# A change to a kernel

A Trainium2 kernel in raw Bass. Each change is traced through the code before it is run; then its result is given, and at the end why.

## The inputs

From the reference program:

~~~python
kernel_name = 'mk_adaln_ffn_d1_seqx_r4_8850f1'
_drawn_inputs = setup_inputs
def setup_inputs(seed: int=0):
    np.random.seed(seed)
    _w = jnp.asarray
    def _rec_inputs():
        import jax
        import jax.numpy as jnp
        _rk = jax.random.key(seed)
        x = -0.000125 + 0.9999 * jax.random.normal(jax.random.fold_in(_rk, 1), (64, 64, 256), jnp.float32)
        _lenS = 64 - jax.random.randint(jax.random.fold_in(_rk, 7), (64,), 0, max(1, 64 // 4) + 1, jnp.int32)
        _lenS2 = 64 - jax.random.randint(jax.random.fold_in(_rk, 8), (64,), 0, max(1, 64 // 4) + 1, jnp.int32)
        itok_B_0_30 = jax.random.randint(jax.random.fold_in(_rk, 11), (64,), 0, 31, jnp.int32)
        return (x, itok_B_0_30)
    x, itok_B_0_30 = _rec_inputs()
    def _L0_cond_setup():
        import jax, jax.numpy as jnp
        import numpy as np
        C, I, O = (32, 256, 256)
        B, T = (64, 128)
        key = jax.random.key(seed)
        kx, kc, kw, kb = jax.random.split(key, 4)
        x = jax.random.normal(kx, (B, T, I), dtype=jnp.float32)
        cat_ids = jax.random.randint(kc, (B,), 0, C)
        W = 0.02 * jax.random.normal(kw, (C, I, O), dtype=jnp.float32)
        b = jnp.zeros((C, O), dtype=jnp.float32)
        return {'x': x, 'cat_ids': cat_ids, 'W': W, 'b': b}
    _L0_cond_all = _L0_cond_setup()
    _L0_cond_in = {k: v for k, v in _L0_cond_all.items() if k in ('W', 'b')}
    del _L0_cond_all
    def _L0_ffn_setup():
        import jax, jax.numpy as jnp
        import numpy as np
        key = jax.random.key(seed)
        k1, k2, k3 = jax.random.split(key, 3)
        B, T, D, E = (4, 512, 256, 8)
        x = jax.random.normal(k1, (B, T, D), dtype=jnp.float32)
        gate_w = jax.random.normal(k2, (E, D), dtype=jnp.float32) * (1.0 / np.sqrt(D))
        bound = float(np.sqrt(6.0 / (D + D)))
        We = jax.random.uniform(k3, (E, D, D), dtype=jnp.float32, minval=-bound, maxval=bound)
        return {'x': x, 'gate_w': gate_w, 'We': We}
    _L0_ffn_all = _L0_ffn_setup()
    _L0_ffn_in = {k: v for k, v in _L0_ffn_all.items() if k in ('gate_w', 'We')}
    del _L0_ffn_all
    return {'x': x, 'itok_B_0_30': itok_B_0_30, 'L0_cond_W': _L0_cond_in['W'], 'L0_cond_b': _L0_cond_in['b'], 'L0_ffn_gate_w': _L0_ffn_in['gate_w'], 'L0_ffn_We': _L0_ffn_in['We']}
def setup_inputs(seed=0):
    import zlib
    import numpy as np
    out = dict(_drawn_inputs(seed))
    spreads = {'L0_cond_b': (0.0, 0.1)}
    factors = {}
    for name, (base, spread) in spreads.items():
        noise = np.random.default_rng([zlib.crc32(name.encode()), seed]).standard_normal(out[name].shape)
        drawn = base * np.exp(spread * noise) if base else spread * noise
        out[name] = jnp.asarray(drawn.astype(out[name].dtype))
    for name, factor in factors.items():
        out[name] = (out[name] * factor).astype(out[name].dtype)
    return out
~~~

## The kernel

This version passes the check below.

~~~python
from contextlib import ExitStack
import concourse.bass as bass
from concourse import mybir
F32 = mybir.dt.float32
F32R = mybir.dt.float32r
I32 = mybir.dt.int32
U32 = mybir.dt.uint32
ALU = mybir.AluOpType
ACT = mybir.ActivationFunctionType
P = 128
RING = 4
def build(nc, x, cat, W, bias, gate, We, out):
    B, T, D = x.shape
    C = W.shape[0]
    E = We.shape[0]
    K = D // P
    BT = P // T
    TILES = B * T // P
    BANKS = E // 2
    M = 2 * D
    assert K * P == D and BT * T == P and TILES % RING == 0 and M == 512
    x_t = x.rearrange("b t d -> (b t) d").rearrange("(n p) d -> n p d", p=P)
    out_t = out.rearrange("b t d -> (b t) d").rearrange("(n p) d -> n p d", p=P)
    ctx = ExitStack()
    with ctx:
        def sb(name, shape, dt=F32):
            return ctx.enter_context(nc.sbuf_tensor(name, shape, dt))
        def pb(name, shape, dt=F32):
            return ctx.enter_context(nc.psum_tensor(name, shape, dt))
        def sem(name):
            return ctx.enter_context(nc.semaphore(name))
        ident = sb("ident", [P, P])
        iota_e = sb("iota_e", [P, E])
        iota_c = sb("iota_c", [C, 1])
        cats = sb("cats", [1, B], I32)
        cats_all = sb("cats_all", [C, B], I32)
        cats_f = sb("cats_f", [C, B])
        onehot_c = sb("onehot_c", [C, B])
        bias_sb = sb("bias_sb", [C, D])
        bias_t = sb("bias_t", [P, K, B])
        gate_sb = sb("gate_sb", [E, D])
        gate_f = sb("gate_f", [P, K, E])
        gate_hl = sb("gate_hl", [P, K, 2, E], F32R)
        we_f = sb("we_f", [P, K, E * D])
        we_hi = sb("we_hi", [P, K, E * D], F32R)
        we_lo = sb("we_lo", [P, K, E * D], F32R)
        x_sb = sb("x_sb", [P, RING, D])
        w_sb = sb("w_sb", [P, RING, BT, K, D])
        w_hi = sb("w_hi", [P, 2, BT, K, D], F32R)
        w_lo = sb("w_lo", [P, 2, BT, K, D], F32R)
        xt = sb("xt", [P, 2, K, BT, 2, T], F32R)
        h_low = sb("h_low", [P, 2, K, BT, T])
        h_bias = sb("h_bias", [P, 2, K, BT, T])
        h_f = sb("h_f", [P, 2, K, BT, T])
        h_hi = sb("h_hi", [P, 2, K, P], F32R)
        h_lo = sb("h_lo", [P, 2, K, P], F32R)
        lg2 = sb("lg2", [P, 2, 2, E])
        lg = sb("lg", [P, 2, E])
        top = sb("top", [P, 2, 8])
        topi = sb("topi", [P, 2, 8], U32)
        topf = sb("topf", [P, 2, 2])
        ex = sb("ex", [P, 2, 1])
        den = sb("den", [P, 2, 1])
        w1 = sb("w1", [P, 2, 1])
        w2 = sb("w2", [P, 2, 1])
        wt1 = sb("wt1", [P, 2, E])
        wt2 = sb("wt2", [P, 2, E])
        wt = sb("wt", [P, 2, E])
        acc = sb("acc", [P, 2, 2, D])
        ps_turn = pb("ps_turn", [P, K, P])
        ps_cond = pb("ps_cond", [P, K, BT, 2, T])
        ps_gate = pb("ps_gate", [P, 512])
        ps_exp = [pb(f"ps_exp{j}", [P, M]) for j in range(BANKS)]
        small_in = sem("small_in")
        x_in = [sem(f"x_in{j}") for j in range(RING)]
        w_in = [sem(f"w_in{j}") for j in range(RING)]
        we_in = [sem(f"we_in{j}") for j in range(BANKS)]
        filled = sem("filled")
        ident_ok = sem("ident_ok")
        catsf_ok = sem("catsf_ok")
        onehot_ok = sem("onehot_ok")
        pre_pe = sem("pre_pe")
        pre_copied = sem("pre_copied")
        gatehi_ok = sem("gatehi_ok")
        gatelo_ok = sem("gatelo_ok")
        wehi_ok = sem("wehi_ok")
        welo_ok = sem("welo_ok")
        turned = sem("turned")
        xhi_ok = sem("xhi_ok")
        xlo_ok = sem("xlo_ok")
        whi_ok = sem("whi_ok")
        wlo_ok = sem("wlo_ok")
        conded = sem("conded")
        hlow_ok = sem("hlow_ok")
        hbias_ok = sem("hbias_ok")
        hf_ok = sem("hf_ok")
        hhi_ok = sem("hhi_ok")
        hlo_ok = sem("hlo_ok")
        gated = sem("gated")
        lg2_ok = sem("lg2_ok")
        lg_ok = sem("lg_ok")
        top_ok = sem("top_ok")
        topi_ok = sem("topi_ok")
        topf_ok = sem("topf_ok")
        ex_ok = sem("ex_ok")
        den_ok = sem("den_ok")
        w1_ok = sem("w1_ok")
        w2_ok = sem("w2_ok")
        wt12_ok = sem("wt12_ok")
        wt_ok = sem("wt_ok")
        banked = sem("banked")
        added = sem("added")
        stored = [sem(f"stored{j}") for j in range(2)]
        block = ctx.enter_context(nc.Block())
        def tiles(eng, step):
            for j in range(RING):
                step(j, j)
            with eng.Fori(1, TILES // RING - 1) as i:
                for j in range(RING):
                    step(i * RING + j, j)
            for j in range(RING):
                step(TILES - RING + j, j)
        def is_past(u, n):
            return not isinstance(u, int) or u >= n
        def is_within(u, n):
            return not isinstance(u, int) or u + n < TILES
        @block.sync
        def _(sp):
            sp.dma_start(cats[:], cat.rearrange("(a b) -> a b", a=1)).then_inc(small_in, 16)
            sp.dma_start(x_sb[:, 0, :], x_t[0]).then_inc(x_in[0], 16)
            sp.dma_start(x_sb[:, 1, :], x_t[1]).then_inc(x_in[1], 16)
            def load_w(u, j):
                for b in range(BT):
                    c = sp.value_load(cats[0:1, bass.ds(u * BT + b, 1)], min_val=0, max_val=C - 1)
                    sp.dma_start(w_sb[:, j, b], W[bass.ds(c, 1)].rearrange("a (k p) o -> p (a k) o", p=P)
                                 ).then_inc(w_in[j], 16)
            sp.wait_ge(small_in, 16 * 4)
            load_w(0, 0)
            load_w(1, 1)
            for n in range(BANKS):
                for e in (2 * n, 2 * n + 1):
                    sp.dma_start(we_f[:, :, e * D:(e + 1) * D], We[e].rearrange("(k p) m -> p k m", p=P)
                                 ).then_inc(we_in[n], 16)
                if n < 2:
                    sp.dma_start(x_sb[:, 2 + n, :], x_t[2 + n]).then_inc(x_in[2 + n], 16)
                    load_w(2 + n, 2 + n)
            def step(u, j):
                if is_within(u, RING):
                    sp.wait_ge(whi_ok, u + 1)
                    sp.wait_ge(wlo_ok, u + 1)
                    load_w(u + RING, j)
                sp.wait_ge(added, (u + 1) * E)
                sp.dma_start(out_t[bass.ds(u, 1)].rearrange("a p d -> p (a d)"), acc[:, j % 2, 1, :]
                             ).then_inc(stored[j % 2], 16)
                if is_within(u, RING):
                    sp.dma_start(x_sb[:, j, :], x_t[bass.ds(u + RING, 1)].rearrange("a p d -> p (a d)")
                                 ).then_inc(x_in[j], 16)
            tiles(sp, step)
            for j in range(2):
                sp.wait_ge(stored[j], 16 * TILES // 2)
        @block.gpsimd
        def _(pool):
            nc.gpsimd.memset(ident[:], 0.0).then_inc(filled, 1)
            nc.gpsimd.iota(iota_e[:], pattern=[[1, E]], base=0, channel_multiplier=0,
                           allow_small_or_imprecise_dtypes=True).then_inc(filled, 1)
            nc.gpsimd.iota(iota_c[:], pattern=[[0, 1]], base=0, channel_multiplier=1,
                           allow_small_or_imprecise_dtypes=True).then_inc(filled, 1)
            pool.wait_ge(filled, 3)
            nc.gpsimd.affine_select(out=ident[:], in_=ident[:], compare_op=ALU.not_equal, fill=1.0, base=0,
                                    pattern=[[-1, P]], channel_multiplier=1).then_inc(ident_ok, 1)
            def split_w(u, j):
                pool.wait_ge(whi_ok, u + 1)
                if is_past(u, 2):
                    pool.wait_ge(conded, u - 1)
                nc.gpsimd.tensor_tensor(w_lo[:, j % 2], w_sb[:, j], w_hi[:, j % 2].bitcast(F32),
                                        ALU.subtract).then_inc(wlo_ok, 1)
            def add_bias(u, j):
                pool.wait_ge(hlow_ok, u + 1)
                if not is_past(u, 1):
                    pool.wait_ge(pre_copied, 2)
                nc.gpsimd.tensor_tensor(h_bias[:, j % 2], h_low[:, j % 2],
                                        bias_t[:, :, bass.ds(u * BT, BT)].unsqueeze(3).to_broadcast([P, K, BT, T]),
                                        ALU.add).then_inc(hbias_ok, 1)
            def split_h(u, j):
                pool.wait_ge(hhi_ok, u + 1)
                if is_past(u, 2):
                    pool.wait_ge(banked, (u - 1) * BANKS)
                nc.gpsimd.tensor_tensor(h_lo[:, j % 2], h_f[:, j % 2].rearrange("p k b t -> p k (b t)"),
                                        h_hi[:, j % 2].bitcast(F32), ALU.subtract).then_inc(hlo_ok, 1)
            split_w(0, 0)
            split_w(1, 1)
            add_bias(0, 0)
            split_h(0, 0)
            def step(u, j):
                if is_within(u, 1):
                    add_bias(u + 1, (j + 1) % RING)
                    split_h(u + 1, (j + 1) % RING)
                if is_within(u, 2):
                    split_w(u + 2, (j + 2) % RING)
            tiles(pool, step)
        @block.scalar
        def _(act):
            act.dma_start(cats_all[:], cat.partition_broadcast(C)).then_inc(small_in, 16)
            act.dma_start(bias_sb[:], bias).then_inc(small_in, 16)
            act.dma_start(gate_sb[:], gate).then_inc(small_in, 16)
            def turn_hi(u, j):
                act.wait_ge(turned, u + 1)
                if is_past(u, 2):
                    act.wait_ge(conded, u - 1)
                nc.scalar.activation(xt[:, j % 2, :, :, 0, :], ps_turn[:].rearrange("p k (b t) -> p k b t", b=BT),
                                     ACT.Copy).then_inc(xhi_ok, 1)
            def w_high(u, j):
                act.wait_ge(w_in[j], (u // RING + 1) * 16 * BT if isinstance(u, int) else (u - j) * (16 * BT // RING) + 16 * BT)
                if is_past(u, 2):
                    act.wait_ge(conded, u - 1)
                    act.wait_ge(wlo_ok, u - 1)
                nc.scalar.activation(w_hi[:, j % 2], w_sb[:, j], ACT.Copy).then_inc(whi_ok, 1)
            def cond_low(u, j):
                act.wait_ge(conded, u + 1)
                if is_past(u, 2):
                    act.wait_ge(hbias_ok, u - 1)
                nc.scalar.activation(h_low[:, j % 2], ps_cond[:, :, :, 1, :], ACT.Copy).then_inc(hlow_ok, 1)
            def h_high(u, j):
                act.wait_ge(hf_ok, u + 1)
                if is_past(u, 2):
                    act.wait_ge(banked, (u - 1) * BANKS)
                    act.wait_ge(hlo_ok, u - 1)
                nc.scalar.activation(h_hi[:, j % 2], h_f[:, j % 2].rearrange("p k b t -> p k (b t)"),
                                     ACT.Copy).then_inc(hhi_ok, 1)
            act.wait_ge(pre_pe, 1)
            nc.scalar.activation(gate_f[:], ps_gate[:, 0:K * E].rearrange("p (k e) -> p k e", k=K),
                                 ACT.Copy).then_inc(pre_copied, 1)
            act.wait_ge(pre_copied, 1)
            nc.scalar.activation(gate_hl[:, :, 0, :], gate_f[:], ACT.Copy).then_inc(gatehi_ok, 1)
            turn_hi(0, 0)
            w_high(0, 0)
            act.wait_ge(pre_pe, 2)
            nc.scalar.activation(bias_t[:], ps_exp[0][:, 0:K * B].rearrange("p (k b) -> p k b", k=K),
                                 ACT.Copy).then_inc(pre_copied, 1)
            turn_hi(1, 1)
            w_high(1, 1)
            cond_low(0, 0)
            h_high(0, 0)
            for n in range(BANKS):
                act.wait_ge(we_in[n], 32)
                nc.scalar.activation(we_hi[:, :, n * M:(n + 1) * M], we_f[:, :, n * M:(n + 1) * M],
                                     ACT.Copy).then_inc(wehi_ok, 1)
            def step(u, j):
                act.wait_ge(gated, u + 1)
                if is_past(u, 2):
                    act.wait_ge(lg_ok, u - 1)
                nc.scalar.activation(lg2[:, j % 2], ps_gate[:, 0:2 * E].rearrange("p (s e) -> p s e", s=2),
                                     ACT.Copy).then_inc(lg2_ok, 1)
                if is_within(u, 1):
                    cond_low(u + 1, (j + 1) % RING)
                act.wait_ge(top_ok, u + 1)
                if is_past(u, 2):
                    act.wait_ge(w2_ok, u - 1)
                nc.scalar.activation(ex[:, j % 2], top[:, j % 2, 0:1], ACT.Exp, bias=top[:, j % 2, 1:2],
                                     scale=-1.0).then_inc(ex_ok, 1)
                if is_within(u, 2):
                    turn_hi(u + 2, (j + 2) % RING)
                if is_within(u, 1):
                    h_high(u + 1, (j + 1) % RING)
                if is_within(u, 2):
                    w_high(u + 2, (j + 2) % RING)
            tiles(act, step)
        @block.vector
        def _(dve):
            dve.wait_ge(small_in, 16 * 4)
            nc.vector.tensor_copy(cats_f[:], cats_all[:]).then_inc(catsf_ok, 1)
            dve.wait_ge(catsf_ok, 1)
            dve.wait_ge(filled, 3)
            nc.vector.tensor_scalar(onehot_c[:], cats_f[:], iota_c[:, 0:1], None, ALU.is_equal).then_inc(onehot_ok, 1)
            dve.wait_ge(gatehi_ok, 1)
            nc.vector.tensor_tensor(gate_hl[:, :, 1, :], gate_f[:], gate_hl[:, :, 0, :].bitcast(F32),
                                    ALU.subtract).then_inc(gatelo_ok, 1)
            def turn_lo(u, j):
                dve.wait_ge(xhi_ok, u + 1)
                nc.vector.tensor_tensor(xt[:, j % 2, :, :, 1, :], ps_turn[:].rearrange("p k (b t) -> p k b t", b=BT),
                                        xt[:, j % 2, :, :, 0, :].bitcast(F32), ALU.subtract).then_inc(xlo_ok, 1)
            def cond_sum(u, j):
                dve.wait_ge(hbias_ok, u + 1)
                if is_past(u, 2):
                    dve.wait_ge(hlo_ok, u - 1)
                nc.vector.tensor_tensor(h_f[:, j % 2], ps_cond[:, :, :, 0, :], h_bias[:, j % 2],
                                        ALU.add).then_inc(hf_ok, 1)
            turn_lo(0, 0)
            turn_lo(1, 1)
            cond_sum(0, 0)
            for n in range(BANKS):
                dve.wait_ge(wehi_ok, n + 1)
                nc.vector.tensor_tensor(we_lo[:, :, n * M:(n + 1) * M], we_f[:, :, n * M:(n + 1) * M],
                                        we_hi[:, :, n * M:(n + 1) * M].bitcast(F32), ALU.subtract).then_inc(welo_ok, 1)
            def step(u, j):
                s = j % 2
                if is_past(u, 2):
                    dve.wait_ge(ex_ok, u - 1)
                dve.wait_ge(lg2_ok, u + 1)
                nc.vector.tensor_tensor(lg[:, s], lg2[:, s, 0], lg2[:, s, 1], ALU.add).then_inc(lg_ok, 1)
                dve.wait_ge(filled, 3)
                dve.wait_ge(lg_ok, u + 1)
                nc.vector.max(top[:, s], lg[:, s]).then_inc(top_ok, 1)
                dve.wait_ge(filled, 3)
                dve.wait_ge(top_ok, u + 1)
                nc.vector.max_index(topi[:, s], top[:, s], lg[:, s]).then_inc(topi_ok, 1)
                dve.wait_ge(topi_ok, u + 1)
                nc.vector.tensor_copy(topf[:, s], topi[:, s, 0:2]).then_inc(topf_ok, 1)
                dve.wait_ge(ex_ok, u + 1)
                nc.vector.tensor_scalar_add(den[:, s], ex[:, s], 1.0).then_inc(den_ok, 1)
                dve.wait_ge(den_ok, u + 1)
                nc.vector.reciprocal(w1[:, s], den[:, s]).then_inc(w1_ok, 1)
                dve.wait_ge(w1_ok, u + 1)
                nc.vector.tensor_tensor(w2[:, s], ex[:, s], w1[:, s], ALU.mult).then_inc(w2_ok, 1)
                dve.wait_ge(w2_ok, u + 1)
                dve.wait_ge(topf_ok, u + 1)
                for wtn, wn, n in ((wt1, w1, 0), (wt2, w2, 1)):
                    nc.vector.tensor_scalar(wtn[:, s], iota_e[:], topf[:, s, n:n + 1], wn[:, s],
                                            ALU.is_equal, ALU.mult).then_inc(wt12_ok, 1)
                dve.wait_ge(wt12_ok, 2 * (u + 1))
                nc.vector.tensor_tensor(wt[:, s], wt1[:, s], wt2[:, s], ALU.add).then_inc(wt_ok, 1)
                dve.wait_ge(wt_ok, u + 1)
                if is_within(u, 1):
                    cond_sum(u + 1, (j + 1) % RING)
                if is_within(u, 2):
                    turn_lo(u + 2, (j + 2) % RING)
                if is_past(u, 2):
                    dve.wait_ge(stored[s], (u - j) * 8 + (j // 2) * 16)
                for e in range(E):
                    if e % 2 == 0:
                        dve.wait_ge(banked, u * BANKS + e // 2 + 1)
                    if e:
                        dve.wait_ge(added, u * E + e)
                    before = x_sb[:, j, :] if e == 0 else acc[:, s, (e + 1) % 2 , :]
                    nc.vector.scalar_tensor_tensor(
                        out=acc[:, s, e % 2, :], in0=ps_exp[e // 2][:, (e % 2) * D:(e % 2 + 1) * D],
                        scalar=wt[:, s, e:e + 1], in1=before, op0=ALU.mult, op1=ALU.add).then_inc(added, 1)
            tiles(dve, step)
        @block.tensor
        def _(pe):
            pe.wait_ge(small_in, 16 * 4)
            pe.wait_ge(ident_ok, 1)
            for k in range(K):
                last = nc.tensor.transpose(ps_gate[:, k * E:(k + 1) * E], gate_sb[:, k * P:(k + 1) * P],
                                           ident[0:E, 0:E])
            last.then_inc(pre_pe, 1)
            pe.wait_ge(onehot_ok, 1)
            for k in range(K):
                last = nc.tensor.matmul(ps_exp[0][:, k * B:(k + 1) * B], bias_sb[:, k * P:(k + 1) * P], onehot_c[:],
                                        start=True, stop=True)
            last.then_inc(pre_pe, 1)
            def turn(u, j):
                pe.wait_ge(x_in[j], (u // RING + 1) * 16 if isinstance(u, int) else (u - j) * (16 // RING) + 16)
                if is_past(u, 1):
                    pe.wait_ge(xlo_ok, u)
                for k in range(K):
                    last = nc.tensor.transpose(ps_turn[:, k, :], x_sb[:, j, k * P:(k + 1) * P], ident[:])
                last.then_inc(turned, 1)
            def cond(u, j):
                s = j % 2
                pe.wait_ge(xlo_ok, u + 1)
                pe.wait_ge(wlo_ok, u + 1)
                if is_past(u, 1):
                    pe.wait_ge(hf_ok, u)
                for b in range(BT):
                    for o in range(K):
                        n = 0
                        for k in range(K):
                            for w in (w_hi, w_lo):
                                n += 1
                                last = nc.tensor.matmul(ps_cond[:, o, b].rearrange("p s t -> p (s t)"),
                                                        w[:, s, b, k, o * P:(o + 1) * P],
                                                        xt[:, s, k, b].rearrange("p s t -> p (s t)"),
                                                        start=(n == 1), stop=(n == 2 * K))
                last.then_inc(conded, 1)
            turn(0, 0)
            turn(1, 1)
            cond(0, 0)
            def step(u, j):
                s = j % 2
                pe.wait_ge(hlo_ok, u + 1)
                if is_past(u, 1):
                    pe.wait_ge(lg2_ok, u)
                else:
                    pe.wait_ge(gatelo_ok, 1)
                    pe.wait_ge(pre_copied, 2)
                n = 0
                for k in range(K):
                    for h in (h_hi, h_lo):
                        n += 1
                        last = nc.tensor.matmul(ps_gate[:, 0:2 * E], h[:, s, k, :],
                                                gate_hl[:, k].rearrange("p s e -> p (s e)"),
                                                start=(n == 1), stop=(n == 2 * K))
                last.then_inc(gated, 1)
                if is_within(u, 1):
                    cond(u + 1, (j + 1) % RING)
                if is_within(u, 2):
                    turn(u + 2, (j + 2) % RING)
                for bank in range(BANKS):
                    if is_past(u, 1):
                        pe.wait_ge(added, (u - 1) * E + 2 * bank + 2)
                    else:
                        pe.wait_ge(welo_ok, bank + 1)
                    cols = slice(bank * M, (bank + 1) * M)
                    n = 0
                    for k in range(K):
                        for h, w in ((h_hi, we_hi), (h_hi, we_lo), (h_lo, we_hi)):
                            n += 1
                            last = nc.tensor.matmul(ps_exp[bank][:], h[:, s, k, :], w[:, k, cols],
                                                    start=(n == 1), stop=(n == 3 * K))
                    last.then_inc(banked, 1)
            tiles(pe, step)
def kernel(x, itok_B_0_30, L0_cond_W, L0_cond_b, L0_ffn_gate_w, L0_ffn_We):
    import numpy as np
    import concourse.bacc as bacc
    from concourse.bass_utils import run_bass_kernel_spmd as run
    nc = bacc.Bacc("TRN2", target_bir_lowering=False, num_devices=1)
    arrays, args = {}, []
    for name, a in (("x", x), ("cat", itok_B_0_30), ("W", L0_cond_W), ("bias", L0_cond_b),
                    ("gate", L0_ffn_gate_w), ("We", L0_ffn_We)):
        a = np.ascontiguousarray(a)
        arrays[name + "_dram"] = a
        args.append(nc.dram_tensor(name + "_dram", a.shape, mybir.dt.from_np(a.dtype), kind="ExternalInput").ap())
    out = nc.dram_tensor("out_dram", x.shape, F32, kind="ExternalOutput").ap()
    build(nc, *args, out)
    r = run(nc, [arrays], core_ids=[0])
    return r.results[0]["out_dram"]
~~~

## The check

Each version is built for the chip and then run in the instruction-level simulator with its race detector on. The run must end, and the outputs must be finite and agree with the reference within bounds. A version can fail by a data race, a semaphore race, a deadlock, NaN or inf, wrong values, a read of memory that it has not written, or a refusal by the build. The simulator fills memory that was never written with NaN and refuses most reads of bytes that still belong to an earlier tile.

## Change 1, to the kernel above

~~~diff
--- before.py
+++ after.py
@@ -46,27 +46,27 @@
         we_lo = sb("we_lo", [P, K, E * D], F32R)
         x_sb = sb("x_sb", [P, RING, D])
         w_sb = sb("w_sb", [P, RING, BT, K, D])
-        w_hi = sb("w_hi", [P, 2, BT, K, D], F32R)
-        w_lo = sb("w_lo", [P, 2, BT, K, D], F32R)
-        xt = sb("xt", [P, 2, K, BT, 2, T], F32R)
-        h_low = sb("h_low", [P, 2, K, BT, T])
-        h_bias = sb("h_bias", [P, 2, K, BT, T])
-        h_f = sb("h_f", [P, 2, K, BT, T])
-        h_hi = sb("h_hi", [P, 2, K, P], F32R)
-        h_lo = sb("h_lo", [P, 2, K, P], F32R)
-        lg2 = sb("lg2", [P, 2, 2, E])
-        lg = sb("lg", [P, 2, E])
-        top = sb("top", [P, 2, 8])
-        topi = sb("topi", [P, 2, 8], U32)
-        topf = sb("topf", [P, 2, 2])
-        ex = sb("ex", [P, 2, 1])
-        den = sb("den", [P, 2, 1])
-        w1 = sb("w1", [P, 2, 1])
-        w2 = sb("w2", [P, 2, 1])
-        wt1 = sb("wt1", [P, 2, E])
-        wt2 = sb("wt2", [P, 2, E])
-        wt = sb("wt", [P, 2, E])
-        acc = sb("acc", [P, 2, 2, D])
+        w_hi = sb("w_hi", [P, RING, BT, K, D], F32R)
+        w_lo = sb("w_lo", [P, RING, BT, K, D], F32R)
+        xt = sb("xt", [P, RING, K, BT, 2, T], F32R)
+        h_low = sb("h_low", [P, RING, K, BT, T])
+        h_bias = sb("h_bias", [P, RING, K, BT, T])
+        h_f = sb("h_f", [P, RING, K, BT, T])
+        h_hi = sb("h_hi", [P, RING, K, P], F32R)
+        h_lo = sb("h_lo", [P, RING, K, P], F32R)
+        lg2 = sb("lg2", [P, RING, 2, E])
+        lg = sb("lg", [P, RING, E])
+        top = sb("top", [P, RING, 8])
+        topi = sb("topi", [P, RING, 8], U32)
+        topf = sb("topf", [P, RING, 2])
+        ex = sb("ex", [P, RING, 1])
+        den = sb("den", [P, RING, 1])
+        w1 = sb("w1", [P, RING, 1])
+        w2 = sb("w2", [P, RING, 1])
+        wt1 = sb("wt1", [P, RING, E])
+        wt2 = sb("wt2", [P, RING, E])
+        wt = sb("wt", [P, RING, E])
+        acc = sb("acc", [P, RING, 2, D])
         ps_turn = pb("ps_turn", [P, K, P])
         ps_cond = pb("ps_cond", [P, K, BT, 2, T])
         ps_gate = pb("ps_gate", [P, 512])
@@ -110,7 +110,7 @@
         wt_ok = sem("wt_ok")
         banked = sem("banked")
         added = sem("added")
-        stored = [sem(f"stored{j}") for j in range(2)]
+        stored = [sem(f"stored{j}") for j in range(RING)]
         block = ctx.enter_context(nc.Block())
         def tiles(eng, step):
             for j in range(RING):
@@ -150,14 +150,14 @@
                     sp.wait_ge(wlo_ok, u + 1)
                     load_w(u + RING, j)
                 sp.wait_ge(added, (u + 1) * E)
-                sp.dma_start(out_t[bass.ds(u, 1)].rearrange("a p d -> p (a d)"), acc[:, j % 2, 1, :]
-                             ).then_inc(stored[j % 2], 16)
+                sp.dma_start(out_t[bass.ds(u, 1)].rearrange("a p d -> p (a d)"), acc[:, j, 1, :]
+                             ).then_inc(stored[j], 16)
                 if is_within(u, RING):
                     sp.dma_start(x_sb[:, j, :], x_t[bass.ds(u + RING, 1)].rearrange("a p d -> p (a d)")
                                  ).then_inc(x_in[j], 16)
             tiles(sp, step)
-            for j in range(2):
-                sp.wait_ge(stored[j], 16 * TILES // 2)
+            for j in range(RING):
+                sp.wait_ge(stored[j], 16 * TILES // RING)
         @block.gpsimd
         def _(pool):
             nc.gpsimd.memset(ident[:], 0.0).then_inc(filled, 1)
@@ -170,33 +170,36 @@
                                     pattern=[[-1, P]], channel_multiplier=1).then_inc(ident_ok, 1)
             def split_w(u, j):
                 pool.wait_ge(whi_ok, u + 1)
-                if is_past(u, 2):
-                    pool.wait_ge(conded, u - 1)
-                nc.gpsimd.tensor_tensor(w_lo[:, j % 2], w_sb[:, j], w_hi[:, j % 2].bitcast(F32),
+                if is_past(u, RING):
+                    pool.wait_ge(conded, u - RING + 1)
+                nc.gpsimd.tensor_tensor(w_lo[:, j], w_sb[:, j], w_hi[:, j].bitcast(F32),
                                         ALU.subtract).then_inc(wlo_ok, 1)
             def add_bias(u, j):
                 pool.wait_ge(hlow_ok, u + 1)
                 if not is_past(u, 1):
                     pool.wait_ge(pre_copied, 2)
-                nc.gpsimd.tensor_tensor(h_bias[:, j % 2], h_low[:, j % 2],
+                nc.gpsimd.tensor_tensor(h_bias[:, j], h_low[:, j],
                                         bias_t[:, :, bass.ds(u * BT, BT)].unsqueeze(3).to_broadcast([P, K, BT, T]),
                                         ALU.add).then_inc(hbias_ok, 1)
             def split_h(u, j):
                 pool.wait_ge(hhi_ok, u + 1)
-                if is_past(u, 2):
-                    pool.wait_ge(banked, (u - 1) * BANKS)
-                nc.gpsimd.tensor_tensor(h_lo[:, j % 2], h_f[:, j % 2].rearrange("p k b t -> p k (b t)"),
-                                        h_hi[:, j % 2].bitcast(F32), ALU.subtract).then_inc(hlo_ok, 1)
+                if is_past(u, RING):
+                    pool.wait_ge(banked, (u - RING + 1) * BANKS)
+                nc.gpsimd.tensor_tensor(h_lo[:, j], h_f[:, j].rearrange("p k b t -> p k (b t)"),
+                                        h_hi[:, j].bitcast(F32), ALU.subtract).then_inc(hlo_ok, 1)
             split_w(0, 0)
+            add_bias(0, 0)
             split_w(1, 1)
-            add_bias(0, 0)
             split_h(0, 0)
+            add_bias(1, 1)
+            split_h(1, 1)
+            split_w(2, 2)
             def step(u, j):
-                if is_within(u, 1):
-                    add_bias(u + 1, (j + 1) % RING)
-                    split_h(u + 1, (j + 1) % RING)
                 if is_within(u, 2):
-                    split_w(u + 2, (j + 2) % RING)
+                    add_bias(u + 2, (j + 2) % RING)
+                    split_h(u + 2, (j + 2) % RING)
+                if is_within(u, 3):
+                    split_w(u + 3, (j + 3) % RING)
             tiles(pool, step)
         @block.scalar
         def _(act):
@@ -205,65 +208,81 @@
             act.dma_start(gate_sb[:], gate).then_inc(small_in, 16)
             def turn_hi(u, j):
                 act.wait_ge(turned, u + 1)
-                if is_past(u, 2):
-                    act.wait_ge(conded, u - 1)
-                nc.scalar.activation(xt[:, j % 2, :, :, 0, :], ps_turn[:].rearrange("p k (b t) -> p k b t", b=BT),
+                if is_past(u, RING):
+                    act.wait_ge(conded, u - RING + 1)
+                nc.scalar.activation(xt[:, j, :, :, 0, :], ps_turn[:].rearrange("p k (b t) -> p k b t", b=BT),
                                      ACT.Copy).then_inc(xhi_ok, 1)
             def w_high(u, j):
                 act.wait_ge(w_in[j], (u // RING + 1) * 16 * BT if isinstance(u, int) else (u - j) * (16 * BT // RING) + 16 * BT)
-                if is_past(u, 2):
-                    act.wait_ge(conded, u - 1)
-                    act.wait_ge(wlo_ok, u - 1)
-                nc.scalar.activation(w_hi[:, j % 2], w_sb[:, j], ACT.Copy).then_inc(whi_ok, 1)
+                if is_past(u, RING):
+                    act.wait_ge(conded, u - RING + 1)
+                    act.wait_ge(wlo_ok, u - RING + 1)
+                nc.scalar.activation(w_hi[:, j], w_sb[:, j], ACT.Copy).then_inc(whi_ok, 1)
             def cond_low(u, j):
                 act.wait_ge(conded, u + 1)
-                if is_past(u, 2):
-                    act.wait_ge(hbias_ok, u - 1)
-                nc.scalar.activation(h_low[:, j % 2], ps_cond[:, :, :, 1, :], ACT.Copy).then_inc(hlow_ok, 1)
+                if is_past(u, RING):
+                    act.wait_ge(hbias_ok, u - RING + 1)
+                nc.scalar.activation(h_low[:, j], ps_cond[:, :, :, 1, :], ACT.Copy).then_inc(hlow_ok, 1)
             def h_high(u, j):
                 act.wait_ge(hf_ok, u + 1)
-                if is_past(u, 2):
-                    act.wait_ge(banked, (u - 1) * BANKS)
-                    act.wait_ge(hlo_ok, u - 1)
-                nc.scalar.activation(h_hi[:, j % 2], h_f[:, j % 2].rearrange("p k b t -> p k (b t)"),
+                if is_past(u, RING):
+                    act.wait_ge(banked, (u - RING + 1) * BANKS)
+                    act.wait_ge(hlo_ok, u - RING + 1)
+                nc.scalar.activation(h_hi[:, j], h_f[:, j].rearrange("p k b t -> p k (b t)"),
                                      ACT.Copy).then_inc(hhi_ok, 1)
+            def gate_copy(u, j):
+                act.wait_ge(gated, u + 1)
+                if is_past(u, RING):
+                    act.wait_ge(lg_ok, u - RING + 1)
+                nc.scalar.activation(lg2[:, j], ps_gate[:, 0:2 * E].rearrange("p (s e) -> p s e", s=2),
+                                     ACT.Copy).then_inc(lg2_ok, 1)
+            def exp_second(u, j):
+                act.wait_ge(top_ok, u + 1)
+                if is_past(u, RING):
+                    act.wait_ge(w2_ok, u - RING + 1)
+                nc.scalar.activation(ex[:, j], top[:, j, 0:1], ACT.Exp, bias=top[:, j, 1:2],
+                                     scale=-1.0).then_inc(ex_ok, 1)
+            turn_hi(0, 0)
+            w_high(0, 0)
             act.wait_ge(pre_pe, 1)
             nc.scalar.activation(gate_f[:], ps_gate[:, 0:K * E].rearrange("p (k e) -> p k e", k=K),
                                  ACT.Copy).then_inc(pre_copied, 1)
             act.wait_ge(pre_copied, 1)
             nc.scalar.activation(gate_hl[:, :, 0, :], gate_f[:], ACT.Copy).then_inc(gatehi_ok, 1)
-            turn_hi(0, 0)
-            w_high(0, 0)
             act.wait_ge(pre_pe, 2)
             nc.scalar.activation(bias_t[:], ps_exp[0][:, 0:K * B].rearrange("p (k b) -> p k b", k=K),
                                  ACT.Copy).then_inc(pre_copied, 1)
             turn_hi(1, 1)
+            cond_low(0, 0)
             w_high(1, 1)
-            cond_low(0, 0)
             h_high(0, 0)
-            for n in range(BANKS):
+            turn_hi(2, 2)
+            cond_low(1, 1)
+            def we_high(n):
                 act.wait_ge(we_in[n], 32)
                 nc.scalar.activation(we_hi[:, :, n * M:(n + 1) * M], we_f[:, :, n * M:(n + 1) * M],
                                      ACT.Copy).then_inc(wehi_ok, 1)
+            we_high(0)
+            gate_copy(0, 0)
+            we_high(1)
+            exp_second(0, 0)
+            h_high(1, 1)
+            w_high(2, 2)
+            we_high(2)
+            we_high(3)
             def step(u, j):
-                act.wait_ge(gated, u + 1)
-                if is_past(u, 2):
-                    act.wait_ge(lg_ok, u - 1)
-                nc.scalar.activation(lg2[:, j % 2], ps_gate[:, 0:2 * E].rearrange("p (s e) -> p s e", s=2),
-                                     ACT.Copy).then_inc(lg2_ok, 1)
                 if is_within(u, 1):
-                    cond_low(u + 1, (j + 1) % RING)
-                act.wait_ge(top_ok, u + 1)
-                if is_past(u, 2):
-                    act.wait_ge(w2_ok, u - 1)
-                nc.scalar.activation(ex[:, j % 2], top[:, j % 2, 0:1], ACT.Exp, bias=top[:, j % 2, 1:2],
-                                     scale=-1.0).then_inc(ex_ok, 1)
+                    gate_copy(u + 1, (j + 1) % RING)
                 if is_within(u, 2):
-                    turn_hi(u + 2, (j + 2) % RING)
+                    cond_low(u + 2, (j + 2) % RING)
+                if is_within(u, 3):
+                    turn_hi(u + 3, (j + 3) % RING)
                 if is_within(u, 1):
-                    h_high(u + 1, (j + 1) % RING)
+                    exp_second(u + 1, (j + 1) % RING)
                 if is_within(u, 2):
-                    w_high(u + 2, (j + 2) % RING)
+                    h_high(u + 2, (j + 2) % RING)
+                if is_within(u, 3):
+                    w_high(u + 3, (j + 3) % RING)
             tiles(act, step)
         @block.vector
         def _(dve):
@@ -272,83 +291,110 @@
             dve.wait_ge(catsf_ok, 1)
             dve.wait_ge(filled, 3)
             nc.vector.tensor_scalar(onehot_c[:], cats_f[:], iota_c[:, 0:1], None, ALU.is_equal).then_inc(onehot_ok, 1)
+            def turn_lo(u, j):
+                dve.wait_ge(xhi_ok, u + 1)
+                nc.vector.tensor_tensor(xt[:, j, :, :, 1, :], ps_turn[:].rearrange("p k (b t) -> p k b t", b=BT),
+                                        xt[:, j, :, :, 0, :].bitcast(F32), ALU.subtract).then_inc(xlo_ok, 1)
+            def cond_sum(u, j):
+                dve.wait_ge(hbias_ok, u + 1)
+                if is_past(u, RING):
+                    dve.wait_ge(hlo_ok, u - RING + 1)
+                nc.vector.tensor_tensor(h_f[:, j], ps_cond[:, :, :, 0, :], h_bias[:, j],
+                                        ALU.add).then_inc(hf_ok, 1)
+            def logits(u, j):
+                if is_past(u, RING):
+                    dve.wait_ge(ex_ok, u - RING + 1)
+                dve.wait_ge(lg2_ok, u + 1)
+                nc.vector.tensor_tensor(lg[:, j], lg2[:, j, 0], lg2[:, j, 1], ALU.add).then_inc(lg_ok, 1)
+            def top_values(u, j):
+                dve.wait_ge(filled, 3)
+                dve.wait_ge(lg_ok, u + 1)
+                nc.vector.max(top[:, j], lg[:, j]).then_inc(top_ok, 1)
+            def top_experts(u, j):
+                dve.wait_ge(filled, 3)
+                dve.wait_ge(top_ok, u + 1)
+                nc.vector.max_index(topi[:, j], top[:, j], lg[:, j]).then_inc(topi_ok, 1)
+            def top_as_float(u, j):
+                dve.wait_ge(topi_ok, u + 1)
+                nc.vector.tensor_copy(topf[:, j], topi[:, j, 0:2]).then_inc(topf_ok, 1)
+            def denominator(u, j):
+                dve.wait_ge(ex_ok, u + 1)
+                nc.vector.tensor_scalar_add(den[:, j], ex[:, j], 1.0).then_inc(den_ok, 1)
+            def first_weight(u, j):
+                dve.wait_ge(den_ok, u + 1)
+                nc.vector.reciprocal(w1[:, j], den[:, j]).then_inc(w1_ok, 1)
+            def second_weight(u, j):
+                dve.wait_ge(w1_ok, u + 1)
+                nc.vector.tensor_tensor(w2[:, j], ex[:, j], w1[:, j], ALU.mult).then_inc(w2_ok, 1)
+            def spread_weights(u, j):
+                dve.wait_ge(w2_ok, u + 1)
+                dve.wait_ge(topf_ok, u + 1)
+                for wtn, wn, n in ((wt1, w1, 0), (wt2, w2, 1)):
+                    nc.vector.tensor_scalar(wtn[:, j], iota_e[:], topf[:, j, n:n + 1], wn[:, j],
+                                            ALU.is_equal, ALU.mult).then_inc(wt12_ok, 1)
+            def all_weights(u, j):
+                dve.wait_ge(wt12_ok, 2 * (u + 1))
+                nc.vector.tensor_tensor(wt[:, j], wt1[:, j], wt2[:, j], ALU.add).then_inc(wt_ok, 1)
+            def add_expert(u, j, e):
+                if e == 0:
+                    dve.wait_ge(wt_ok, u + 1)
+                    if is_past(u, RING):
+                        dve.wait_ge(stored[j], (u - j) * (16 // RING))
+                if e % 2 == 0:
+                    dve.wait_ge(banked, u * BANKS + e // 2 + 1)
+                if e:
+                    dve.wait_ge(added, u * E + e)
+                before = acc[:, j, (e + 1) % 2, :] if e else x_sb[:, j, :]
+                nc.vector.scalar_tensor_tensor(
+                    out=acc[:, j, e % 2, :], in0=ps_exp[e // 2][:, (e % 2) * D:(e % 2 + 1) * D],
+                    scalar=wt[:, j, e:e + 1], in1=before, op0=ALU.mult, op1=ALU.add).then_inc(added, 1)
+            def we_low(n):
+                dve.wait_ge(wehi_ok, n + 1)
+                nc.vector.tensor_tensor(we_lo[:, :, n * M:(n + 1) * M], we_f[:, :, n * M:(n + 1) * M],
+                                        we_hi[:, :, n * M:(n + 1) * M].bitcast(F32), ALU.subtract).then_inc(welo_ok, 1)
+            turn_lo(0, 0)
             dve.wait_ge(gatehi_ok, 1)
             nc.vector.tensor_tensor(gate_hl[:, :, 1, :], gate_f[:], gate_hl[:, :, 0, :].bitcast(F32),
                                     ALU.subtract).then_inc(gatelo_ok, 1)
-            def turn_lo(u, j):
-                dve.wait_ge(xhi_ok, u + 1)
-                nc.vector.tensor_tensor(xt[:, j % 2, :, :, 1, :], ps_turn[:].rearrange("p k (b t) -> p k b t", b=BT),
-                                        xt[:, j % 2, :, :, 0, :].bitcast(F32), ALU.subtract).then_inc(xlo_ok, 1)
-            def cond_sum(u, j):
-                dve.wait_ge(hbias_ok, u + 1)
-                if is_past(u, 2):
-                    dve.wait_ge(hlo_ok, u - 1)
-                nc.vector.tensor_tensor(h_f[:, j % 2], ps_cond[:, :, :, 0, :], h_bias[:, j % 2],
-                                        ALU.add).then_inc(hf_ok, 1)
-            turn_lo(0, 0)
             turn_lo(1, 1)
             cond_sum(0, 0)
-            for n in range(BANKS):
-                dve.wait_ge(wehi_ok, n + 1)
-                nc.vector.tensor_tensor(we_lo[:, :, n * M:(n + 1) * M], we_f[:, :, n * M:(n + 1) * M],
-                                        we_hi[:, :, n * M:(n + 1) * M].bitcast(F32), ALU.subtract).then_inc(welo_ok, 1)
+            turn_lo(2, 2)
+            cond_sum(1, 1)
+            we_low(0)
+            for part in (logits, top_values, top_experts, top_as_float):
+                part(0, 0)
+            we_low(1)
+            for part in (denominator, first_weight, second_weight, spread_weights, all_weights):
+                part(0, 0)
+            we_low(2)
+            we_low(3)
             def step(u, j):
-                s = j % 2
-                if is_past(u, 2):
-                    dve.wait_ge(ex_ok, u - 1)
-                dve.wait_ge(lg2_ok, u + 1)
-                nc.vector.tensor_tensor(lg[:, s], lg2[:, s, 0], lg2[:, s, 1], ALU.add).then_inc(lg_ok, 1)
-                dve.wait_ge(filled, 3)
-                dve.wait_ge(lg_ok, u + 1)
-                nc.vector.max(top[:, s], lg[:, s]).then_inc(top_ok, 1)
-                dve.wait_ge(filled, 3)
-                dve.wait_ge(top_ok, u + 1)
-                nc.vector.max_index(topi[:, s], top[:, s], lg[:, s]).then_inc(topi_ok, 1)
-                dve.wait_ge(topi_ok, u + 1)
-                nc.vector.tensor_copy(topf[:, s], topi[:, s, 0:2]).then_inc(topf_ok, 1)
-                dve.wait_ge(ex_ok, u + 1)
-                nc.vector.tensor_scalar_add(den[:, s], ex[:, s], 1.0).then_inc(den_ok, 1)
-                dve.wait_ge(den_ok, u + 1)
-                nc.vector.reciprocal(w1[:, s], den[:, s]).then_inc(w1_ok, 1)
-                dve.wait_ge(w1_ok, u + 1)
-                nc.vector.tensor_tensor(w2[:, s], ex[:, s], w1[:, s], ALU.mult).then_inc(w2_ok, 1)
-                dve.wait_ge(w2_ok, u + 1)
-                dve.wait_ge(topf_ok, u + 1)
-                for wtn, wn, n in ((wt1, w1, 0), (wt2, w2, 1)):
-                    nc.vector.tensor_scalar(wtn[:, s], iota_e[:], topf[:, s, n:n + 1], wn[:, s],
-                                            ALU.is_equal, ALU.mult).then_inc(wt12_ok, 1)
-                dve.wait_ge(wt12_ok, 2 * (u + 1))
-                nc.vector.tensor_tensor(wt[:, s], wt1[:, s], wt2[:, s], ALU.add).then_inc(wt_ok, 1)
-                dve.wait_ge(wt_ok, u + 1)
-                if is_within(u, 1):
-                    cond_sum(u + 1, (j + 1) % RING)
+                def ahead(part):
+                    if is_within(u, 1):
+                        part(u + 1, (j + 1) % RING)
+                ahead(logits)
+                ahead(top_values)
+                ahead(top_experts)
+                ahead(top_as_float)
+                if is_within(u, 3):
+                    turn_lo(u + 3, (j + 3) % RING)
+                add_expert(u, j, 0)
+                ahead(denominator)
+                add_expert(u, j, 1)
+                ahead(first_weight)
                 if is_within(u, 2):
-                    turn_lo(u + 2, (j + 2) % RING)
-                if is_past(u, 2):
-                    dve.wait_ge(stored[s], (u - j) * 8 + (j // 2) * 16)
-                for e in range(E):
-                    if e % 2 == 0:
-                        dve.wait_ge(banked, u * BANKS + e // 2 + 1)
-                    if e:
-                        dve.wait_ge(added, u * E + e)
-                    before = x_sb[:, j, :] if e == 0 else acc[:, s, (e + 1) % 2 , :]
-                    nc.vector.scalar_tensor_tensor(
-                        out=acc[:, s, e % 2, :], in0=ps_exp[e // 2][:, (e % 2) * D:(e % 2 + 1) * D],
-                        scalar=wt[:, s, e:e + 1], in1=before, op0=ALU.mult, op1=ALU.add).then_inc(added, 1)
+                    cond_sum(u + 2, (j + 2) % RING)
+                add_expert(u, j, 2)
+                ahead(second_weight)
+                add_expert(u, j, 3)
+                ahead(spread_weights)
+                add_expert(u, j, 4)
+                ahead(all_weights)
+                for e in range(5, E):
+                    add_expert(u, j, e)
             tiles(dve, step)
         @block.tensor
         def _(pe):
-            pe.wait_ge(small_in, 16 * 4)
-            pe.wait_ge(ident_ok, 1)
-            for k in range(K):
-                last = nc.tensor.transpose(ps_gate[:, k * E:(k + 1) * E], gate_sb[:, k * P:(k + 1) * P],
-                                           ident[0:E, 0:E])
-            last.then_inc(pre_pe, 1)
-            pe.wait_ge(onehot_ok, 1)
-            for k in range(K):
-                last = nc.tensor.matmul(ps_exp[0][:, k * B:(k + 1) * B], bias_sb[:, k * P:(k + 1) * P], onehot_c[:],
-                                        start=True, stop=True)
-            last.then_inc(pre_pe, 1)
             def turn(u, j):
                 pe.wait_ge(x_in[j], (u // RING + 1) * 16 if isinstance(u, int) else (u - j) * (16 // RING) + 16)
                 if is_past(u, 1):
@@ -357,7 +403,7 @@
                     last = nc.tensor.transpose(ps_turn[:, k, :], x_sb[:, j, k * P:(k + 1) * P], ident[:])
                 last.then_inc(turned, 1)
             def cond(u, j):
-                s = j % 2
+                s = j
                 pe.wait_ge(xlo_ok, u + 1)
                 pe.wait_ge(wlo_ok, u + 1)
                 if is_past(u, 1):
@@ -373,42 +419,59 @@
                                                         xt[:, s, k, b].rearrange("p s t -> p (s t)"),
                                                         start=(n == 1), stop=(n == 2 * K))
                 last.then_inc(conded, 1)
-            turn(0, 0)
-            turn(1, 1)
-            cond(0, 0)
-            def step(u, j):
-                s = j % 2
+            def logits(u, j):
                 pe.wait_ge(hlo_ok, u + 1)
                 if is_past(u, 1):
                     pe.wait_ge(lg2_ok, u)
                 else:
                     pe.wait_ge(gatelo_ok, 1)
-                    pe.wait_ge(pre_copied, 2)
                 n = 0
                 for k in range(K):
                     for h in (h_hi, h_lo):
                         n += 1
-                        last = nc.tensor.matmul(ps_gate[:, 0:2 * E], h[:, s, k, :],
+                        last = nc.tensor.matmul(ps_gate[:, 0:2 * E], h[:, j, k, :],
                                                 gate_hl[:, k].rearrange("p s e -> p (s e)"),
                                                 start=(n == 1), stop=(n == 2 * K))
                 last.then_inc(gated, 1)
+            def experts(u, j, bank):
+                if is_past(u, 1):
+                    pe.wait_ge(added, (u - 1) * E + 2 * bank + 2)
+                else:
+                    pe.wait_ge(welo_ok, bank + 1)
+                cols = slice(bank * M, (bank + 1) * M)
+                n = 0
+                for k in range(K):
+                    for h, w in ((h_hi, we_hi), (h_hi, we_lo), (h_lo, we_hi)):
+                        n += 1
+                        last = nc.tensor.matmul(ps_exp[bank][:], h[:, j, k, :], w[:, k, cols],
+                                                start=(n == 1), stop=(n == 3 * K))
+                last.then_inc(banked, 1)
+            pe.wait_ge(ident_ok, 1)
+            turn(0, 0)
+            pe.wait_ge(small_in, 16 * 4)
+            for k in range(K):
+                last = nc.tensor.transpose(ps_gate[:, k * E:(k + 1) * E], gate_sb[:, k * P:(k + 1) * P],
+                                           ident[0:E, 0:E])
+            last.then_inc(pre_pe, 1)
+            pe.wait_ge(onehot_ok, 1)
+            for k in range(K):
+                last = nc.tensor.matmul(ps_exp[0][:, k * B:(k + 1) * B], bias_sb[:, k * P:(k + 1) * P], onehot_c[:],
+                                        start=True, stop=True)
+            last.then_inc(pre_pe, 1)
+            turn(1, 1)
+            cond(0, 0)
+            turn(2, 2)
+            cond(1, 1)
+            logits(0, 0)
+            def step(u, j):
                 if is_within(u, 1):
-                    cond(u + 1, (j + 1) % RING)
+                    logits(u + 1, (j + 1) % RING)
                 if is_within(u, 2):
-                    turn(u + 2, (j + 2) % RING)
+                    cond(u + 2, (j + 2) % RING)
+                if is_within(u, 3):
+                    turn(u + 3, (j + 3) % RING)
                 for bank in range(BANKS):
-                    if is_past(u, 1):
-                        pe.wait_ge(added, (u - 1) * E + 2 * bank + 2)
-                    else:
-                        pe.wait_ge(welo_ok, bank + 1)
-                    cols = slice(bank * M, (bank + 1) * M)
-                    n = 0
-                    for k in range(K):
-                        for h, w in ((h_hi, we_hi), (h_hi, we_lo), (h_lo, we_hi)):
-                            n += 1
-                            last = nc.tensor.matmul(ps_exp[bank][:], h[:, s, k, :], w[:, k, cols],
-                                                    start=(n == 1), stop=(n == 3 * K))
-                    last.then_inc(banked, 1)
+                    experts(u, j, bank)
             tiles(pe, step)
 def kernel(x, itok_B_0_30, L0_cond_W, L0_cond_b, L0_ffn_gate_w, L0_ffn_We):
     import numpy as np
~~~

### Trace

1. The diff, hunk by hunk.
 - Buffers: `w_hi`, `w_lo`, `xt`, `h_*`, `lg2` … `wt` and `acc` go from 2 slots to RING = 4.
 - Semaphores: `stored` grows from 2 to 4.
 - SP: the store uses `acc[:, j, 1, :]` and `stored[j]`, with a final wait of `16 * TILES // RING`.
 - Pool: slots are `j`, reuse waits are `u - RING + 1`, `add_bias`/`split_h` run 2 ahead and `split_w` 3 ahead.
 - ACT: the same slots and waits; `gate_copy` and `exp_second` run 1 ahead, `cond_low` and `h_high` 2 ahead, `turn_hi` and `w_high` 3 ahead. The preamble is reordered.
 - DVE: routing for tile u+1 is interleaved with `add_expert` for u; `cond_sum` is 2 ahead and `turn_lo` 3 ahead.
 - PE: `logits` 1 ahead, `cond` 2, `turn` 3. `turn(0, 0)` comes before the small inputs, and `pe.wait_ge(pre_copied, 2)` is gone.

2. Space. B=64, T=64, D=256, K=2, BT=2, E=8, TILES=32. Bytes per partition: `we_f/hi/lo` 3×16384, `w_sb/w_hi/w_lo` 3×16384, `xt` 8192, `acc` 8192, five `h_*` 5×4096, `x_sb` 4096. This is 139264, and the small tensors add a few KiB. The Trainium skill's SBUF page gives about 208 KiB usable. PSUM shapes do not change. Closed.

3. Preamble: can it deadlock?
 - PE: `ident_ok`, turn(0) on `x_in[0]`≥16, `small_in`≥64, gate transposes (pre_pe 1), `onehot_ok`, bias matmuls (pre_pe 2), turn(1) on `xlo_ok`≥1, cond(0) on `wlo_ok`≥1.
 - ACT: turn_hi(0), then w_high(0) on `w_in[0]`, which SP issues after `small_in` 64. That depends only on DMAs. Then gate_f, gate_hl, bias_t, turn_hi(1), cond_low(0).
 - DVE: onehot, turn_lo(0), gate low half, turn_lo(1), cond_sum(0).
 - Pool: split_w(0), then add_bias(0) on `hlow_ok` 1 and `pre_copied` 2, both reached by ACT before it needs `hf_ok`. cond_sum(0) raises `hf_ok` 1, so h_high(0) runs.
 - PE turn(2) needs `xlo_ok` 2 and `x_in[2]`; cond(1) needs `wlo_ok` 2 (w_high(1) precedes h_high(0) on ACT) and `hf_ok` 1. ACT turn_hi(2), cond_low(1); Pool split_h(0), add_bias(1); DVE turn_lo(2), cond_sum(1).
 - PE logits(0) needs `hlo_ok` 1 and `gatelo_ok`. ACT we_high(0), gate_copy(0), we_high(1), exp_second(0) on `top_ok` 1. DVE's matching order is we_low(0), logits to top_as_float, we_low(1) on `wehi_ok` 2, then denominator on `ex_ok` 1. Neither waits on a later item of the other.
 - h_high(1) has `hf_ok` 2, so Pool split_h(1) follows; w_high(2) then releases split_w(2). No cycle.

4. Does the removed `pre_copied` wait leave `ps_exp[0]` exposed? The bias copy on ACT reads it; experts(0,0,0) writes it. PE logits(0) waits `hlo_ok` 1, from split_h(0), which follows add_bias(0) on Pool and also needs `hhi_ok`, hence `hf_ok`, hence `hbias_ok` 1. That add_bias ran after `pool.wait_ge(pre_copied, 2)`. The chain of completion semaphores reaches PE. For `ps_gate`, `gatelo_ok` comes after `gatehi_ok`, after `pre_copied` 1. Both closed.

5. Steady step u=8: does any engine wait on something later in the ring?
 - PE logits(9): `hlo_ok`≥10 (Pool step 7), `lg2_ok`≥9 (ACT step 7). cond(10): `xlo_ok`≥11, `wlo_ok`≥11, `hf_ok`≥10, all from step 7. turn(11): `x_in[3]`≥48, from SP step 7, whose reload follows `added`≥64, tile 7 complete. PE has already issued experts(7), so that is reachable.
 - ACT: gate_copy(9), cond_low(10), turn_hi(11); then exp_second(9) on `top_ok` 10, which DVE raises before turn_lo(11).
 - DVE: turn_lo(11) needs turn_hi(11), which sits before exp_second on ACT. add_expert(8,0) needs `banked` 33, and experts(8,0) needs `added` 58, already past. denominator(9) needs ex 9. cond_sum(10) needs `hbias_ok` 11, from Pool's add_bias(10), released by cond_low(10).
 - h_high(10) then gets `hf_ok` 11; split_h(10) follows; w_high(11) takes weights issued by SP step 7, and split_w(11) follows. No cycle.

6. First and last trips. turn_hi(3) in step 0 has `is_past(3, 4)` false; tile 4 in step 1 waits `conded`≥1. In the middle loop u is 4 to 27, so u+3 ≤ 30. At 28, u+3 = 31 is done; at 29 it is skipped, while u+2 = 31 runs; at 30, u+1 = 31. Each tile is handled once. With look-ahead 3, `(u - j)` stays a multiple of 4: u=4i+2+3, j=1 gives 4(i+1), so the `x_in` and `w_in` counts are right.

7. Slot reuse, tile u over u-4.
 - `xt`: turn_hi waits `conded`≥u-3; turn_lo follows by `xhi_ok`. `w_hi`: `conded` and `wlo_ok` at u-3. `w_lo`: `conded`≥u-3.
 - `h_low`: `hbias_ok`≥u-3. `h_bias` has no explicit reuse wait on Pool. Is cond_sum(u-4) finished? `hlow_ok` u+1 implies cond(u), which waited `hf_ok`≥u, so it is.
 - `h_f`: `hlo_ok`≥u-3 covers both h_high and split_h reads. `h_hi/h_lo`: `banked`≥(u-3)*4 is all of tile u-4; logits precede on PE, whose matmuls complete in program order per the Trainium skill's TensorE page.
 - `lg2`: `lg_ok`≥u-3. `lg`: the `ex_ok` wait alone does not cover max_index, but top_as_float already made DVE wait `topi_ok` for u-4.
 - `top`: ACT's read is covered by `ex_ok`. `topi`, `den`, `w1`, `wt1/wt2`, `topf`: their readers were awaited through `topf_ok`, `w1_ok`, `w2_ok`, `wt12_ok` and `wt_ok`. `ex`: `w2_ok`≥u-3.
 - `wt[j+1]`, rewritten at step u before add_expert(u,5): its last reader was tile u-3, and `added`≥u*8+4 is already passed.

8. `acc` and stores. At u=4, `stored[0]` must reach (4-0)*4 = 16: store of tile 0. At u=31, (31-3)*4 = 112 = seven stores. The final wait is 128 = eight. Store u starts after `added`≥(u+1)*8, and slot reuse waits for its store, so only one store is in flight per semaphore. Within a tile, `added`≥u*8+e orders the ping-pong; e=7 writes half 1, which is stored.

9. DVE same-engine reads. The Trainium skill's VectorE page warns that a read after a write without a semaphore can be stale. Interleaving keeps `lg_ok`, `top_ok`, `topi_ok`, `den_ok`, `w1_ok`, `w2_ok`/`topf_ok`, `wt12_ok` and `wt_ok` ahead of each reader. add_expert(u,0) holds `wt_ok`≥u+1.

10. PSUM. `ps_turn`: turn(u) waits `xlo_ok`≥u, turn_lo follows turn_hi. `ps_cond`: `hf_ok`≥u covers DVE, and ACT through `hbias_ok`. `ps_gate`: `lg2_ok`≥u. `ps_exp[bank]`: `added`≥(u-1)*8+2*bank+2 covers both reads. No two engines share a bank at once, and accumulation groups are still closed one after another.

11. `w_sb` and `x_sb`: load_w(u+4) still waits `whi_ok` and `wlo_ok` at u+1. Reloading `x_sb` after `added`≥(u+1)*8 covers turn(u), which PE issued before experts(u). turn(0) reads `ident` after `ident_ok` and x after `x_in[0]`. Closed.

12. Weighing: no fault found. The riskiest new access is Pool's write of `h_bias[:, j]` with no reuse wait of its own, closed by `pe.wait_ge(hf_ok, u)` in cond. The dropped `pre_copied` wait is second, closed by add_bias(0). The arithmetic is unchanged. The forecast is a pass.

Verdict before the run: it passes the check (chance of passing: 92 in 100).

### Result

The version passed the check.

## Why change 1 passed

A near version deadlocked:

~~~text
DeadlockException: Deadlock detected!
simulate(): machine quiescent with 55 timeline(s) still parked — deadlock:
  core 0 I-1004: parked on SemWait { wait: SyncWait { sync_type: semaphore, id: 130, ant_name: Some("hbias_ok"), wait_mode: sem_ge_imm, wait_value: Some(1), wait_reg: None }, receive_overhead_ns: 7 }
  core 0 I-1763: parked on SemWait { wait: SyncWait { sync_type: semaphore, id: 131, ant_name: Some("hf_ok"), wait_mode: sem_ge_imm, wait_value: Some(1), wait_reg: None }, receive_overhead_ns: 29 }
[cut]
~~~

From that version to this one:

~~~diff
--- before.py
+++ after.py
@@ -188,9 +188,11 @@
                 nc.gpsimd.tensor_tensor(h_lo[:, j], h_f[:, j].rearrange("p k b t -> p k (b t)"),
                                         h_hi[:, j].bitcast(F32), ALU.subtract).then_inc(hlo_ok, 1)
-            for n in range(3):
-                split_w(n, n)
-            for n in range(2):
-                add_bias(n, n)
-                split_h(n, n)
+            split_w(0, 0)
+            add_bias(0, 0)
+            split_w(1, 1)
+            split_h(0, 0)
+            add_bias(1, 1)
+            split_h(1, 1)
+            split_w(2, 2)
             def step(u, j):
                 if is_within(u, 2):
~~~

The near version broke in Pool's preamble. A queue that runs in order must not put a wait ahead of the instruction that indirectly feeds it; this rule comes from the code's waits.

ACT reaches `w_high(2, 2)` only after `h_high(0, 0)`, which waits for `hf_ok` 1. `cond_sum(0, 0)` raises it after `hbias_ok` 1, and `add_bias(0, 0)` raises that. So Pool must issue `add_bias(0, 0)` before `split_w(2, 2)`, which waits for `whi_ok` 3. The passing lines do this: `add_bias(0, 0)` stands second and `split_w(2, 2)` last. `split_w(1, 1)` may precede `split_h(0, 0)` because ACT runs `w_high(1, 1)` before `h_high(0, 0)`.

The near version ran `for n in range(3): split_w(n, n)` first. Pool then held on `whi_ok` 3 while ACT held on `hf_ok` 1 and DVE on `hbias_ok` 1, a closed ring. The message shows I-1004 parked on `hbias_ok` 1, likely `cond_sum(0, 0)`, and I-1763 parked on `hf_ok` 1, likely `h_high(0, 0)` or PE's `cond(1, 1)`, which waits for the same value. Pool's own parked wait is not in the printed part of the message.

The trace in hindsight. The forecast was right. Step 3 decided it: it followed the preamble's waits in queue order, found that ACT reaches `hlow_ok` 1 and `pre_copied` 2, on which `add_bias(0)` waits, before it needs `hf_ok`, and put `w_high(2)` before `split_w(2)`. Step 12 ranked the `h_bias` reuse as the riskiest access, while the near version broke on the Pool order that step 3 closed.

Recounted: 139264 bytes, `x_in[3]` 48, `banked` 33, `added` 58, and `stored` 16, 112 and 128. The result settles, for the simulator, the doubts about a preamble cycle, the dropped `pre_copied` wait and slot reuse. A chip was not run.

To carry over. When a software pipeline is deepened and its prologue reordered, list each engine's prologue in issue order and follow every wait back. A producer such as `add_bias(0, 0)` must not sit behind a look-ahead item whose own wait depends on it through other engines.
